# A change to a kernel

A Trainium2 kernel in Tile. Each change is traced through the code before it is run; then its result is given, and at the end why.

## The inputs

From the reference program:

~~~python
kernel_name = 'mk_seq_preln_d2_jaxref_r4_9938b0'
~~~

The reference program's inputs, by name, type and shape:

~~~text
L0_attn_x: float32 [4, 1024, 256]
L0_attn_W_qkv: float32 [256, 768]
L0_attn_W_out: float32 [256, 256]
L0_ffn_gate_w: float32 [256, 8]
L0_ffn_gate_b: float32 [8]
L0_ffn_rw1: float32 [8, 256, 512]
L0_ffn_rb1: float32 [8, 512]
L0_ffn_rw2: float32 [8, 256, 512]
L0_ffn_rb2: float32 [8, 512]
L0_ffn_rw3: float32 [8, 512, 256]
L0_ffn_rb3: float32 [8, 256]
L0_ffn_sw1: float32 [2, 256, 512]
L0_ffn_sb1: float32 [2, 512]
L0_ffn_sw2: float32 [2, 256, 512]
L0_ffn_sb2: float32 [2, 512]
L0_ffn_sw3: float32 [2, 512, 256]
L0_ffn_sb3: float32 [2, 256]
L1_attn_wq: float32 [256, 256]
L1_attn_bq: float32 [256]
L1_attn_wk: float32 [256, 256]
L1_attn_bk: float32 [256]
L1_attn_wv: float32 [256, 256]
L1_attn_bv: float32 [256]
L1_attn_wo: float32 [256, 256]
L1_attn_bo: float32 [256]
L1_attn_gamma: float32 [256]
L1_attn_beta: float32 [256]
L1_ffn_gate_w: float32 [256, 8]
L1_ffn_experts: float32 [8, 256, 256]
~~~

## The kernel

This version passes the check below. Parts that the changes do not touch are left out, as marked.

~~~python
from contextlib import ExitStack
import concourse.bass as bass
import concourse.tile as tile
from concourse import mybir
from concourse._compat import with_exitstack
from concourse.masks import make_identity
F32 = mybir.dt.float32
F32R = mybir.dt.float32r
BF16 = mybir.dt.bfloat16
I32 = mybir.dt.int32
U32 = mybir.dt.uint32
AF = mybir.ActivationFunctionType
ALU = mybir.AluOpType
AX = mybir.AxisListType
PSUM = bass.MemoryType.PSUM
P = 128
D = 256
NB = 4
S = 1024
NT = NB * S // P
UT = 4
UN = UT * P
NU = NT // UT
H = 16
DH = 16
WIN = 64
E = 8
FF = 512
NF = FF // P
CAP = S // E
EPS = 1e-5
CLIP = 1e-6
NEG = -1e30
# ... lines 34 to 67 left out
):
    nc = tc.nc
    mm = nc.tensor.matmul
    const = ctx.enter_context(tc.tile_pool(name="const", bufs=1))
    small = ctx.enter_context(tc.tile_pool(name="small", bufs=3))
    work = ctx.enter_context(tc.tile_pool(name="work", bufs=3))
    psa = ctx.enter_context(tc.tile_pool(name="psa", bufs=3, space=PSUM))
    psb = ctx.enter_context(tc.tile_pool(name="psb", bufs=1, space=PSUM))
    def two_banks():
        return psa.tile([P, 1024], F32, tag="two", name="two")
    def acc_bank():
        return psb.tile([P, 512], F32, tag="acc", name="acc")
    def misc_bank():
        return psb.tile([P, 512], F32, tag="misc", name="misc")
    def one_bank():
        turns.append(0)
        return acc_bank() if len(turns) % 2 else misc_bank()
# ... lines 85 to 88 left out
    for i in range(NT):
        xt = const.tile([P, D], F32, tag=f"x{i}", name=f"x{i}")
        nc.sync.dma_start(out=xt, in_=x_rows[i * P : (i + 1) * P, :])
        x_t.append(xt)
    ident = const.tile([P, P], F32, tag="ident", name="ident")
    make_identity(nc, ident)
    identb = const.tile([P, P], BF16, tag="identb", name="identb")
    make_identity(nc, identb)
    eps_t = const.tile([P, 1], F32, tag="eps", name="eps_t")
    nc.vector.memset(eps_t, EPS)
    dsel = const.tile([P, P], F32, tag="dsel", name="dsel")
# ... lines 100 to 103 left out
        compare_op=ALU.not_equal,
        fill=1.0,
        base=-DH,
        pattern=[[-32, 4], [0, 32]],
        channel_multiplier=1,
    )
    minus_row = const.tile([P, 1], F32, tag="minus_row", name="minus_row")
    nc.vector.tensor_reduce(minus_row, dsel, AX.X, ALU.max, negate=True)
    mv_all = const.tile([P, NT, 2], F32, tag="mv_all", name="mv_all")
    rstd_all = const.tile([P, NT], F32, tag="rstd_all", name="rstd_all")
    def note(i: int):
        st = small.tile([P, 6], F32, tag="st", name="st")
        nc.vector.bn_stats(st, x_t[i])
        nc.vector.bn_aggr(mv_all[:, i, :], st)
    def roots(i0: int, i1: int):
        std = small.tile([P, NT], F32, tag="std", name="std")
        nc.scalar.activation(std[:, i0:i1], mv_all[:, i0:i1, 1], AF.Sqrt, bias=eps_t)
        nc.vector.reciprocal(rstd_all[:, i0:i1], std[:, i0:i1])
    def normalise(*args, **kw):
        for _ in normalise_steps(*args, **kw):
            pass
    def normalise_steps(
        u: int, xnT, base: int, each=None, into=None, bank=one_bank
    ):
        for j in range(UT):
            i = u * UT + j
            xn = into(i) if into else work.tile([P, D], F32, tag="xn", name="xn")
            nc.vector.tensor_scalar(
                xn, x_t[i], mv_all[:, i, 0:1], rstd_all[:, i : i + 1], ALU.subtract, ALU.mult
            )
            if each is not None:
                each(i, xn)
            tp = bank()
            for kc in range(2):
                nc.tensor.transpose(tp[:, kc * P : (kc + 1) * P], xn[:, kc * P : (kc + 1) * P], ident)
            nc.scalar.copy(
                xnT[:, :, (i - base) * P : (i - base + 1) * P],
                tp[:, : 2 * P].rearrange("p (k t) -> p k t", k=2),
            )
            yield
    with ExitStack() as lc:
        wpool = lc.enter_context(tc.tile_pool(name="a0_w", bufs=1))
        pool = lc.enter_context(tc.tile_pool(name="a0", bufs=2))
        ST = S // P
        WK = WIN + P
        wv_t = wpool.tile([P, 2, D], F32, name="wv0_t")
# ... lines 150 to 153 left out
        with tc.tile_pool(name="a0_raw", bufs=1) as rpool:
            for n in range(2):
                w_raw = rpool.tile([P, 2, D], F32, name=f"w_raw{n}")
# ... lines 157 to 160 left out
                w_t = wpool.tile([P, 2, D], F32, name=f"wqk_t{n}")
                for kc in range(2):
                    for j in range(2):
                        half = slice(j * P, (j + 1) * P)
                        (nc.vector if j else nc.gpsimd).tensor_copy(
                            w_t[:, kc, half].rearrange("p (r g d) -> p g r d", r=4, d=DH),
                            w_raw[:, kc, half].rearrange("p (g r d) -> p g r d", r=4, d=DH),
                        )
                wqk_t.append(w_t)
        wo_t = wpool.tile([P, 2, D], F32, name="wo0_t")
        nc.scalar.dma_start(out=wo_t, in_=w_out.rearrange("(k p) e -> p k e", p=P))
        mask_q = wpool.tile([P, 2, WK], BF16, name="mask_q")
        nc.gpsimd.memset(mask_q, 0.0)
        nc.gpsimd.affine_select(
            out=mask_q, in_=mask_q, compare_op=ALU.is_ge, fill=NEG,
            base=-1, pattern=[[0, 2], [1, WK]], channel_multiplier=-1,
        )
        nc.gpsimd.affine_select(
            out=mask_q, in_=mask_q, compare_op=ALU.is_ge, fill=NEG,
            base=WIN, pattern=[[0, 2], [-1, WK]], channel_multiplier=1,
        )
        low_rows = wpool.tile([P, 1], F32, name="low_rows")
        spread = wpool.tile([P, P], F32, name="spread")
        nc.gpsimd.memset(spread, 0.0)
        nc.gpsimd.affine_select(
            out=spread.rearrange("p (r c) -> p r c", r=4)[:, :, :DH],
            in_=spread.rearrange("p (r c) -> p r c", r=4)[:, :, :DH],
            compare_op=ALU.not_equal, fill=1.0,
            base=0, pattern=[[-32, 4], [-1, DH]], channel_multiplier=1,
        )
        nc.vector.tensor_reduce(low_rows, spread, AX.X, ALU.max)
        q_buf, k_buf = [], []
        for n in range(2):
            q = wpool.tile([P, 4, S], F32, name=f"qT{n}")
            nc.gpsimd.memset(q[:, 1::2], 0.0)
            q_buf.append(q)
            k = wpool.tile([P, 4, S], F32, name=f"kT{n}")
            nc.gpsimd.memset(k[:, 1::2], 0.0)
            nc.vector.tensor_scalar(k[:, 1::2], k[:, 1::2], minus_row, None, ALU.add)
            k_buf.append(k)
        vals = {}
        def project(u: int):
            b, uu = divmod(u, S // UN)
            ahead = list(range((u + 1) * UT, (u + 4) * UT)) if u in (1, 4) else []
            xnT = pool.tile([P, 2, UN], F32, tag="xnT", name="xnT_a0")
            yield from normalise_steps(u, xnT, u * UT, bank=misc_bank)
            cols = slice(uu * UN, (uu + 1) * UN)
            q, k = q_buf[b % 2], k_buf[b % 2]
            for n in range(2):
                for j in range(2):
                    ps = two_banks()[:, :UN]
                    for kc in range(2):
                        mm(
                            ps,
                            lhsT=wqk_t[n][:, kc, j * P : (j + 1) * P],
# ... lines 216 to 219 left out
                    if n:
# ... lines 221 to 223 left out
                        high = pool.tile([P, UN], F32, tag="high", name="high")
                        nc.scalar.copy(high, ps)
                    else:
                        high = q[:, 2 * j, cols]
                        nc.scalar.activation(high, ps, AF.Copy, scale=DH**-0.5)
                    for r in range(4):
                        nc.sync.dma_start(
                            out=(k if n else q)[32 * r : 32 * r + DH, 2 * j + 1, cols],
                            in_=high[32 * r + DH : 32 * r + 32],
                        )
# ... lines 234 to 237 left out
            for jp in range(UT // 2):
                ps = two_banks()
                for jj in range(2):
                    j = 2 * jp + jj
                    for kc in range(2):
                        mm(
                            ps[:, jj * 512 : jj * 512 + D],
                            lhsT=xnT[:, kc, j * P : (j + 1) * P],
# ... lines 246 to 249 left out
                for jj in range(2):
                    v = pool.tile([P, H, 32], F32, tag="v0", name="v0", bufs=11)
# ... lines 252 to 265 left out
        def products(mask, lo: int, n: int, gp: int, left, l0: int, right, r0: int):
            scs = [two_banks(), two_banks()]
            banks = [scs[r // 2][:, (r % 2) * 512 : (r % 2) * 512 + 2 * WK] for r in range(4)]
            parts = [bk.rearrange("p (g c) -> p g c", g=2)[:, :, lo : lo + n] for bk in banks]
            if mask is not None:
                for part in parts:
                    mm(
                        part, lhsT=identb, rhs=mask[:, :, lo : lo + n], start=True, stop=False,
                        skip_group_check=True,
                    )
            rows = 32 if mask is None else DH
            for gg in range(2):
                g = 2 * gp + gg
                for r in range(4):
                    mm(
                        parts[r][:, gg, :],
                        lhsT=left[32 * r : 32 * r + rows, g, l0 : l0 + P],
                        rhs=right[32 * r : 32 * r + rows, g, r0 : r0 + n],
                        start=(mask is None and gg == 0),
                        stop=(gg == 1),
                        skip_group_check=True,
                    )
            return [
                sc.rearrange("p (r c) -> p r c", r=2)[:, :, : 2 * WK].rearrange(
                    "p r (g c) -> p r g c", g=2
                )[:, :, :, lo : lo + n]
                for sc in scs
            ]
        tops = {}
        def maxima(i: int, gp: int):
            b, t = divmod(i, ST)
            lo = 0 if t else WIN
            q, k = q_buf[b % 2], k_buf[b % 2]
            scs = products(mask_q, lo, WK - lo, gp, q, t * P, k, t * P - WIN + lo)
            if gp == 0:
                tops[i] = small.tile([P, 4, 4], F32, tag="top0", name="top0")
            for ab in range(2):
                nc.vector.tensor_reduce(
                    tops[i][:, 2 * ab : 2 * ab + 2, 2 * gp : 2 * gp + 2], scs[ab], AX.X, ALU.max
                )
        def put_maxima(i: int):
            b, t = divmod(i, ST)
            ps = misc_bank()
            nc.tensor.transpose(ps[:H, :P], tops.pop(i).rearrange("p r g -> p (r g)"), ident)
            topT = small.tile([H, P], F32, tag="topT", name="topT")
            nc.vector.tensor_copy(topT, ps[:H, :P])
            for r in range(4):
                nc.sync.dma_start(
                    out=q_buf[b % 2][32 * r + DH : 32 * r + DH + 1, :, t * P : (t + 1) * P],
                    in_=topT[4 * r : 4 * r + 4, :],
                )
        def weigh(i: int, gp: int):
            b, t = divmod(i, ST)
            n = WK if t < ST - 1 else P
            scs = products(None, 0, n, gp, k_buf[b % 2], t * P, q_buf[b % 2], t * P)
            pt = pool.tile([P, 4, 2, WK], F32, tag=f"pT{gp}", name=f"pT{gp}", bufs=3)
            for ab in range(2):
                nc.scalar.activation(pt[:, 2 * ab : 2 * ab + 2, :, :n], scs[ab], AF.Exp)
            heads = pt.rearrange("p r g c -> p (r g) c")
            nc.gpsimd.affine_select(
                out=heads[:, :, :P], in_=heads[:, :, :P], compare_op=ALU.is_ge, fill=0.0,
                base=0, pattern=[[0, 8], [1, P]], channel_multiplier=-1,
            )
            nc.gpsimd.affine_select(
                out=heads[:, :, WIN:n], in_=heads[:, :, WIN:n], compare_op=ALU.is_ge, fill=0.0,
                base=-1, pattern=[[0, 8], [-1, n - WIN]], channel_multiplier=1,
            )
            return pt
        def sums(i: int, gp: int, pt, before, oT_ps):
            for gg in range(2):
                g = 2 * gp + gg
                for r in range(4):
                    mm(
                        oT_ps[32 * r : 32 * r + 32, g * P : (g + 1) * P],
                        lhsT=vals[i][:, 4 * g + r, :],
                        rhs=pt[:, r, gg, :P],
                        start=True,
                        stop=(before is None),
                        skip_group_check=True,
                    )
                if before is None:
                    continue
                for r in range(4):
                    mm(
                        oT_ps[32 * r : 32 * r + 32, g * P : g * P + WIN],
                        lhsT=vals[i - 1][:, 4 * g + r, :],
                        rhs=before[:, r, gg, P:],
                        start=False,
                        stop=True,
                        skip_group_check=True,
                    )
        def put_out(i: int, oT):
# ... lines 358 to 361 left out
            rec = small.tile([P, H, 1], F32, tag="rec0", name="rec0")
            nc.vector.reciprocal(rec[:, :, 0], by_head[:, :, DH])
            c = pool.tile([P, D], F32, tag="ctx", name="ctx0")
# ... lines 365 to 374 left out
            cT = pool.tile([P, 2, P], F32, tag="cT", name="cT0")
# ... lines 376 to 382 left out
        AHEAD = 3
        outs, between = [], []
        def some(n: int):
            for _ in range(n):
                jobs = outs or between
                if jobs and next(jobs[0], jobs) is jobs:
                    jobs.pop(0)
# ... lines 390 to 404 left out
        for i in range(NT + 1):
# ... lines 406 to 430 left out
            if i:
                oT = work.tile([P, 512], F32, tag="oT", name="oT0", bufs=2)
# ... lines 433 to 437 left out
    def paced(ins, other):
        tc.add_manual_dep(
            ins,
            other.name,
            mybir.DependencyInfo(mybir.DependencyClass.Sync, mybir.DependencyReason.DATA),
            reason="pace",
        )
    fc = ctx.enter_context(ExitStack())
    fpool = fc.enter_context(tc.tile_pool(name="f1_w", bufs=1))
    fdram = fc.enter_context(tc.tile_pool(name="f1_d", bufs=1, space=bass.MemoryType.DRAM))
    GB = 2
    GE = GB * E
    TB = S // P
    GT = GB * TB
    gw1 = fpool.tile([P, 2, E], F32, name="gw1")
    nc.sync.dma_start(out=gw1, in_=gate1_w.rearrange("(k p) e -> p k e", p=P))
    expert_no_i = fpool.tile([P, E], I32, name="expert_no_i")
    nc.gpsimd.iota(expert_no_i, pattern=[[1, E]], base=0, channel_multiplier=0)
    expert_no = fpool.tile([P, 1, E], F32, name="expert_no")
    nc.vector.tensor_copy(expert_no[:, 0, :], expert_no_i)
    first_slot = fpool.tile([P, 1, E], F32, name="first_slot")
    nc.vector.tensor_scalar(first_slot, expert_no, float(CAP), -1.0, ALU.mult, ALU.add)
    place1_i = fpool.tile([P, 1], I32, name="place1_i")
    nc.gpsimd.iota(place1_i, pattern=[[0, 1]], base=1, channel_multiplier=1)
    place1 = fpool.tile([P, 1], F32, name="place1")
    nc.vector.tensor_copy(place1, place1_i)
    gates = fpool.tile([P, NT, E], F32, name="gates")
    xn_d = [fdram.tile([S, D], F32, name=f"xn_d{b}") for b in range(NB)]
    y_d = [fdram.tile([E * CAP + 1, D], F32, name=f"y_d{b}") for b in range(NB)]
    rank_d = [fdram.tile([S * E, 1], F32, name=f"rank_d{b}") for b in range(GB)]
    none = fpool.tile([P, S * E // P], F32, name="none")
# ... lines 469 to 475 left out
    ones1 = fpool.tile([P, P], F32, name="ones1")
    nc.gpsimd.memset(ones1, 1.0)
    ffn0 = ExitStack()
    with ExitStack() as lc:
        wpool = ffn0.enter_context(tc.tile_pool(name="f0_w", bufs=1))
        spool = ffn0.enter_context(tc.tile_pool(name="f0_s", bufs=2))
        pool = ffn0.enter_context(tc.tile_pool(name="f0", bufs=2))
        f0pool = pool
        SPARE = 4
        kept = ExitStack()
        kpool = kept.enter_context(tc.tile_pool(name="f0_k", bufs=1))
        xnT = wpool.tile([P, 2, NT * P], F32, name="xnT_f0")
        dram = fc.enter_context(tc.tile_pool(name="f0_d", bufs=1, space=bass.MemoryType.DRAM))
        NE = E + 2
        BT = 2 * P
        NTILE = 2 * NT + E - 1
        PAIRS = (NTILE - E - 1) // 2
        NBLK = NTILE - PAIRS
# ... lines 494 to 499 left out
        xs_d = dram.tile([NTILE * P, D], F32, name="xs_d")
        ys_d = dram.tile([NTILE * P, D], F32, name="ys_d")
        gw = wpool.tile([P, 2, E], F32, name="gw")
        nc.sync.dma_start(out=gw, in_=gate0_w.rearrange("(k p) e -> p k e", p=P))
        gb = wpool.tile([P, E], F32, name="gb")
        nc.gpsimd.dma_start(out=gb, in_=gate0_b.partition_broadcast(P))
        sb3_b = wpool.tile([P, D], F32, name="sb3_b")
        for k in range(2):
            t = pool.tile([P, D], F32, tag="yr0", name="sb3_k", bufs=7)
# ... lines 509 to 514 left out
        down_i = wpool.tile([P, E], I32, name="down_i")
        nc.gpsimd.iota(down_i, pattern=[[-1, E]], base=E, channel_multiplier=0)
        down = wpool.tile([P, 1, E], F32, name="down")
        nc.vector.tensor_copy(down[:, 0, :], down_i)
        before_m = wpool.tile([P, P], BF16, name="before_m")
# ... lines 520 to 524 left out
        ones_b = wpool.tile([P, P], BF16, name="ones_b")
        nc.gpsimd.memset(ones_b, 1.0)
        full_i = wpool.tile([P, NT], I32, name="full_i")
        nc.gpsimd.iota(full_i, pattern=[[P, NT]], base=0, channel_multiplier=0)
        full = wpool.tile([P, 1, NT], F32, name="full")
        nc.vector.tensor_copy(full[:, 0, :], full_i)
        blk_i = wpool.tile([P, NBLK], I32, name="blk_i")
# ... lines 532 to 535 left out
        blk = wpool.tile([P, NBLK, 1], F32, name="blk")
        nc.vector.tensor_copy(blk[:, :, 0], blk_i)
        number = wpool.tile([P, 1, E], F32, name="number")
        nc.vector.tensor_scalar(number, down, -1.0, float(E), ALU.mult, ALU.add)
        picked = [wpool.tile([P, NT, E], F32, name=f"picked{k}") for k in range(2)]
        weight = [fpool.tile([P, NT, 1], F32, name=f"weight{k}") for k in range(2)]
        marks = wpool.tile([P, NT, E], BF16, name="marks")
        logits = wpool.tile([P, NT, E], F32, name="logits")
# ... lines 544 to 565 left out
        def choose():
            def t2(name):
                return small.tile([P, NT, 1], F32, tag=f"{name}_g", name=name)
            def wide(a):
                return a.to_broadcast([P, NT, E])
# ... lines 571 to 574 left out
            pr = wpool.tile([P, NT, E], F32, name="pr")
# ... lines 576 to 580 left out
            for k in range(2):
                v.tensor_reduce(weight[k][:, :, 0], pr, AX.X, ALU.max)
                eq = wpool.tile([P, NT, E], F32, tag="by_expert", name=f"eq{k}")
# ... lines 584 to 591 left out
        def kept_rows(i: int):
            xn_all.append(kpool.tile([P, D], F32, name=f"xn_kept{i}"))
            return xn_all[i]
        def load_expert(epool, w1, w2, w3):
            w1_t = epool.tile([P, 2, FF], F32, tag="w1", name="w1_t")
            nc.sync.dma_start(out=w1_t, in_=w1.rearrange("(k p) f -> p k f", p=P))
            w2_t = epool.tile([P, 2, FF], F32, tag="w2", name="w2_t")
            nc.sync.dma_start(out=w2_t, in_=w2.rearrange("(k p) f -> p k f", p=P))
            w3_t = epool.tile([P, NF, D], F32, tag="w3", name="w3_t")
            nc.sync.dma_start(out=w3_t, in_=w3.rearrange("(f p) d -> p f d", p=P))
            return w1_t, w2_t, w3_t
        def shared(*args):
            for _ in shared_steps(*args):
                pass
        def shared_steps(e: int, weights, u: int):
            w1_t, w2_t, w3_t = weights
            cols = slice(u * UN, (u + 1) * UN)
            glu = f0pool.tile([P, NF, UN], F32, tag="glu", name="glu")
            for f in range(NF):
# ... lines 611 to 620 left out
                act = f0pool.tile([P, UN], F32, tag="act", name="act", bufs=3)
# ... lines 622 to 650 left out
        for n, (rb, sb) in enumerate(((rb1, sb1), (rb2, sb2))):
            b_raw = wpool.tile([NE, FF], F32, name=f"b_raw{n}")
# ... lines 653 to 655 left out
        first = load_expert(spool, sw1[0], sw2[0], sw3[0])
        zeros = wpool.tile([P, 1, D], F32, name="zeros")
# ... lines 658 to 664 left out
        for u in range(NU):
            normalise(u, xnT, 0, into=kept_rows)
            gate(u)
            if u == 0:
                for n, b_raw in enumerate(b_raws):
# ... lines 670 to 676 left out
                    bt = wpool.tile([P, NF, NE], F32, name=f"bT{n}")
# ... lines 678 to 701 left out
        pos = wpool.tile([P, NT + 1, E], F32, name="pos")
        nc.vector.tensor_copy(pos, pos_ps)
        v = nc.vector
        over = wpool.tile([P, E, NT], F32, tag="by_expert", name="over")
# ... lines 706 to 711 left out
        tiles = wpool.tile([P, 2, E], F32, name="tiles")
# ... lines 713 to 716 left out
        single = wpool.tile([P, E], F32, name="single")
# ... lines 718 to 722 left out
        for step in (1, 2, 4, 8):
            sums = wpool.tile([P, 2 * E], F32, name=f"ends{step}")
# ... lines 725 to 727 left out
        gap = wpool.tile([P, 1], F32, name="gap")
# ... lines 729 to 731 left out
        begins = wpool.tile([P, 2, E], F32, name="begins")
        v.tensor_tensor(begins.rearrange("p o e -> p (o e)"), ends, lens, ALU.subtract)
        v.tensor_scalar(begins, begins, float(P), None, ALU.mult)
        paired = wpool.tile([P, 1, E], F32, name="paired")
# ... lines 736 to 738 left out
        behind = wpool.tile([P, NT, E], F32, tag="by_expert", name="behind")
# ... lines 740 to 746 left out
        for k in range(2):
            v.tensor_tensor(picked[k], picked[k], pos[:, :NT, :], ALU.mult)
            slot_f = wpool.tile([P, NT], F32, name=f"slot_f{k}")
            v.tensor_reduce(slot_f, picked[k], AX.X, ALU.add)
            slot = fpool.tile([P, NT], I32, name=f"slot{k}")
            v.tensor_copy(slot, slot_f)
            slots.append(slot)
        ended = wpool.tile([P, NBLK, 2 * E], F32, name="ended")
# ... lines 755 to 760 left out
        owner = wpool.tile([P, NBLK, 1], F32, name="owner")
        v.tensor_reduce(owner[:, :, 0], ended, AX.X, ALU.add)
        v.tensor_scalar(owner, owner, 2.0 * E - 1.0, None, ALU.min)
        lone = wpool.tile([P, NBLK, 1], F32, name="lone")
        v.tensor_scalar(lone, owner, float(E), -float(E), ALU.is_ge, ALU.mult)
        v.tensor_tensor(owner, owner, lone, ALU.add)
        past = wpool.tile([P, NBLK, E], F32, name="past")
        owner_i = wpool.tile([P, NBLK], I32, name="owner_i")
# ... lines 769 to 776 left out
        for n in range(2):
            bb = wpool.tile([P, NF, NBLK], F32, name=f"b_blk{n}")
            for f in range(NF):
                by_e = pool.tile([P, NBLK, E], F32, tag="by_e", name="by_e", bufs=1)
# ... lines 781 to 807 left out
        epool = lc.enter_context(tc.tile_pool(name="f0_e", bufs=3))
        bpool = lc.enter_context(tc.tile_pool(name="f0_b", bufs=2))
        for t0, nt, n in order:
# ... lines 811 to 816 left out
            b3_t = bpool.tile([P, 1, D], F32, tag="b3", name="b3_t")
# ... lines 818 to 820 left out
            xb = bpool.tile([P, 2, D], F32, tag="xb", name="xb", bufs=2)
# ... lines 822 to 832 left out
            xbT = bpool.tile([P, 2, BT], F32, tag="xbT", name="xbT")
# ... lines 834 to 836 left out
            glu = pool.tile([P, NF, BT], F32, tag="glu", name="glu_b")
            fs = 512 // cols
            for f0 in range(0, NF, fs):
# ... lines 840 to 851 left out
                for ff in range(fs):
                    f = f0 + ff
                    act = pool.tile([P, BT], F32, tag="act", name="act_b", bufs=3)
# ... lines 855 to 878 left out
            yb = bpool.tile([P, 2, D], F32, tag="yb", name="yb")
# ... lines 880 to 888 left out
    def wait(n: int):
        for _ in range(n):
            yield 0
    def gate_steps(i0: int, i1: int, bank, lag: int):
        std = small.tile([P, NT], F32, tag="std", name="std")
# ... lines 894 to 898 left out
        for t in range(i0, i1):
            xn = gpool.tile([P, D], F32, tag="xng", name="xng", bufs=4)
# ... lines 901 to 908 left out
        for j in range(0, i1 - i0, 2):
# ... lines 910 to 915 left out
            xT = gpool.tile([P, 4, P], F32, tag="xTg", name="xTg")
# ... lines 917 to 939 left out
    def share_steps(g: int, bank, lag: int):
        mine = gates[:, g * GT : (g + 1) * GT, :]
        by_seq = mine.rearrange("p (b t) e -> p b t e", b=GB)
        for _ in range(8):
            part = small.tile([P, GB, E], F32, tag="part", name="part")
# ... lines 945 to 952 left out
            rc = small.tile([P, GB, 1, E], F32, tag="rc", name="rc")
            nc.vector.reciprocal(rc[:, :, 0, :], ps[:, :GE].rearrange("p (b e) -> p b e", b=GB))
            nc.vector.tensor_tensor(by_seq, by_seq, rc.to_broadcast([P, GB, TB, E]), ALU.mult)
            rsum = small.tile([P, GT, 1], F32, tag="rsum", name="rsum")
# ... lines 957 to 960 left out
    def choose_steps(g: int, bank, chosen, after):
        by_tile = gpool.tile([P, TB, GE], F32, tag="by_tile", name="by_tile", bufs=1)
# ... lines 963 to 967 left out
        cur = gpool.tile([GE, S], F32, tag="cur", name="cur")
# ... lines 969 to 976 left out
        top_v = gpool.tile([GE, CAP], F32, tag="top_v", name="top_v", bufs=1)
        top_i = gpool.tile([GE, CAP], U32, tag="top_i", name="top_i", bufs=1)
        for k in range(CAP // 8):
# ... lines 980 to 984 left out
            if k < CAP // 8 - 1:
                nxt = gpool.tile([GE, S], F32, tag="cur", name="cur")
# ... lines 987 to 991 left out
        top_f = gpool.tile([GE, CAP], F32, tag="top_f", name="top_f", bufs=1)
# ... lines 993 to 996 left out
        slot_gate = gpool.tile([P, GE], F32, tag="slot_gate", name="slot_gate", bufs=1)
        nc.vector.tensor_copy(slot_gate, ps[:, :GE])
        slot_tok = gpool.tile([P, GE], F32, tag="slot_tok", name="slot_tok", bufs=1)
        nc.vector.tensor_copy(slot_tok, ps[:, GE : 2 * GE])
        slot_row = gpool.tile([P, GE], I32, tag="slot_row", name="slot_row", bufs=1)
# ... lines 1002 to 1005 left out
    def experts_on(g: int, pool, chosen, w_all, beside=None):
        slot_gate, _, slot_row = chosen[g]
        rows = {}
        def gather(m: int):
            for n in (2 * m, 2 * m + 1):
                xg = rows[n] = pool.tile([P, D], F32, tag="xg", name="xg", bufs=6)
                nc.gpsimd.indirect_dma_start(
                    out=xg[:, :],
                    out_offset=None,
                    in_=xn_d[g * GB + n // E][:, :],
                    in_offset=bass.IndirectOffsetOnAxis(ap=slot_row[:, n : n + 1], axis=0),
                )
        def product(m: int, xgT):
# ... lines 1019 to 1028 left out
            for h in range(2):
                b, e = divmod(2 * m + h, E)
                yg = pool.tile([P, D], F32, tag="yg", name="yg", bufs=4)
# ... lines 1032 to 1039 left out
        for m in range(GE // 2 + 1):
            if m < GE // 2:
# ... lines 1042 to 1049 left out
                xgT = pool.tile([P, 4, P], F32, tag="xgT", name="xgT", bufs=3)
# ... lines 1051 to 1058 left out
    def back(g: int, rank, order: str, queue, rows):
        def t3(name):
            return gpool.tile([P, GT, E], F32, tag=name, name=name, bufs=1)
        key = t3("key")
        nc.vector.tensor_scalar(key, rank, float(E), None, ALU.mult)
        nc.vector.tensor_tensor(key, key, expert_no.to_broadcast([P, GT, E]), ALU.add)
        best = gpool.tile([P, GT, 1], F32, tag="best", name="best", bufs=1)
# ... lines 1066 to 1069 left out
        taken = gpool.tile([P, GT], F32, tag="taken", name="taken", bufs=1)
        nc.vector.tensor_scalar(taken, best[:, :, 0], E - 0.5, None, ALU.is_gt)
        src_f = gpool.tile([P, GT], F32, tag="src_f", name="src_f", bufs=1)
# ... lines 1073 to 1077 left out
        src_row = gpool.tile([P, GT], I32, tag="src_row", name="src_row", bufs=1)
        nc.vector.tensor_copy(src_row, src_f)
        for j in range(GT):
# ... lines 1081 to 1083 left out
            yr = rows.tile([P, D], F32, tag=f"yr{g}", name="yr", bufs=8)
# ... lines 1085 to 1092 left out
    def read_ranks():
        rank = gpool.tile([P, GT, E], F32, tag="rank", name="rank", bufs=1)
        for b in range(GB):
            nc.sync.dma_start(
                out=rank[:, b * TB : (b + 1) * TB, :],
                in_=rank_d[b].rearrange("(t p e) o -> p t (e o)", p=P, e=E),
            )
        return rank
    chosen = {}
    with ExitStack() as lc:
        wpool = lc.enter_context(tc.tile_pool(name="a1_w", bufs=1, side="right"))
        apool = lc.enter_context(tc.tile_pool(name="a1_e", bufs=2, side="right"))
        dram = lc.enter_context(tc.tile_pool(name="a1_d", bufs=2, space=bass.MemoryType.DRAM))
        HN = S // H
        HU = UN // HN
        NP = NT
        RING = 4
        TOGETHER = (3, 7, 11, 15, 19, 23, 27, 29, 30, 31)
        wv_t = wpool.tile([P, 2, D], F32, name="wv_t")
        nc.sync.dma_start(out=wv_t, in_=wv.rearrange("(k p) e -> p k e", p=P))
        wqk_t = []
        for n, w in enumerate((wq, wk)):
            w_raw = apool.tile([P, 2, D], F32, tag="split", name=f"w1_raw{n}")
            nc.sync.dma_start(out=w_raw, in_=w.rearrange("(k p) e -> p k e", p=P))
            w_t = wpool.tile([P, 2, D], F32, name=f"w1_t{n}")
# ... lines 1118 to 1123 left out
        b_raw = wpool.tile([4, P], F32, name="b1_raw")
# ... lines 1125 to 1131 left out
        b_col = wpool.tile([P, 4], F32, name="b1_col")
        nc.vector.tensor_copy(b_col, ps[:, :4])
        nc.vector.tensor_scalar(b_col[:, :2], b_col[:, :2], DH**-0.5, None, ALU.mult)
        bv_b = wpool.tile([P, 1, 8, DH], F32, name="bv_b")
# ... lines 1136 to 1140 left out
        HR = 4 * DH
        q_ring, k_ring, top_ring = [], [], []
        def rings(wpool, pairs: int, tops: int):
            for _ in range(pairs):
                n = len(q_ring)
                q_ring.append(wpool.tile([P, S], F32R, name=f"q_st{n}"))
                k_ring.append(wpool.tile([P, S], F32R, name=f"k_st{n}"))
            for _ in range(tops):
                st = wpool.tile([P, S], F32R, name=f"top_st{len(top_ring)}")
                nc.vector.memset(st.bitcast(F32), 0.0)
                top_ring.append(st)
        rings(wpool, 2, 1)
        minus = wpool.tile([P, P], F32R, name="minus")
# ... lines 1154 to 1158 left out
        def project(u: int):
            xnT = normed[u] = apool.tile([P, 2, UN], F32, tag="xnT", name="xnT_a1", bufs=1)
            for jp in range(UT // 2):
                xns = []
                for i in (u * UT + 2 * jp, u * UT + 2 * jp + 1):
                    xn = work.tile([P, D], F32, tag="xn", name="xn")
# ... lines 1165 to 1180 left out
            for n, w_t in enumerate(wqk_t):
# ... lines 1182 to 1191 left out
                split = apool.tile([P, 2, 2, UN], F32R, tag="split", name="split")
# ... lines 1193 to 1200 left out
                d = dram.tile([HU, 2, DH, H, HN], F32, tag=f"halves{n}", name=f"halves{n}")
# ... lines 1202 to 1209 left out
        def values(u: int):
            xnT = normed.pop(u)
            v_t = pool.tile([P, HU, 8, 32], F32, tag="v_t", name="v_t")
# ... lines 1213 to 1234 left out
        def load(p: int):
            u, i = divmod(p, UT)
            q_st, k_st = q_ring[p % RING].bitcast(F32), k_ring[p % RING].bitcast(F32)
            for hh in range(2):
# ... lines 1239 to 1241 left out
                for m in range(2):
                    row = HR * hh + 2 * DH * m
                    nc.sync.dma_start(out=q_st[row : row + 2 * DH], in_=q_d)
                    for row in (row, row + DH):
                        nc.sync.dma_start(
                            out=k_st[row : row + DH], in_=k_d[DH * m : DH * m + DH]
                        )
        def maxima(p: int, j: int, kk: int, tops):
            q_st, k_st = q_ring[p % RING], k_ring[p % RING]
            sc = two_banks().rearrange("p (h c) -> p h c", h=2)
            for hh in range(2):
                rows = slice(HR * hh, HR * hh + HR)
                mm(
                    sc[:, hh],
                    lhsT=q_st[rows, j * P : (j + 1) * P],
                    rhs=k_st[rows, kk * 512 : (kk + 1) * 512],
                    start=True,
                    stop=True,
                )
            newest["vector"] = nc.vector.tensor_reduce(tops[:, :, j, kk], sc, AX.X, ALU.max).ins
        def max_rows(p: int, tops):
            top = small.tile([P, 2 * 8], F32, tag="top", name="top")
# ... lines 1264 to 1268 left out
            split = small.tile([16, 2, P], F32R, tag="top_split", name="top_split")
# ... lines 1270 to 1273 left out
            d = dram.tile([2, 2, S], F32, tag="tops_d", name="tops_d", bufs=3)
# ... lines 1275 to 1283 left out
        def scores(p: int, k: int, rp: int):
# ... lines 1285 to 1297 left out
            pt = pool.tile([P, 1024], F32, tag="pT", name="pT", bufs=6)
            newest["scalar"] = nc.scalar.activation(pt, sc, AF.Exp).ins
            return pt
        def sums(p: int, k: int, hh: int, pts, oT_ps):
            n = 2 * p + hh
            for r in range(4):
                newest["tensor"] = mm(
                    oT_ps[32 * r : 32 * r + 32, hh * D : (hh + 1) * D],
                    lhsT=vals[n // HU][:, n % HU, k, :],
                    rhs=pts[r // 2][:, hh * 512 + (r % 2) * D : hh * 512 + (r % 2 + 1) * D],
                    start=(k == 0 and hh == 0),
                    stop=(k == 7),
                    skip_group_check=True,
                ).ins
        ys = []
        def put_out(i: int, oT):
# ... lines 1314 to 1319 left out
            rec = small.tile([P, 4, 4, 1], F32, tag="rec1", name="rec1")
            nc.vector.reciprocal(rec[:, :, :, 0], by_chunk[:, :, :, DH])
            c = pool.tile([P, D], F32, tag="ctx", name="ctx")
# ... lines 1323 to 1333 left out
            cT = pool.tile([P, 2, P], F32, tag="cT", name="cT")
# ... lines 1335 to 1339 left out
            y = pool.tile([P, D], F32, tag="y", name="y", bufs=5)
# ... lines 1341 to 1351 left out
        def finish(i0: int, ys):
            n = len(ys)
            lag = 2 if i0 + n < NT else 0
            mv = small.tile([P, 4, 2], F32, tag="mv1", name="mv1")
            for j in range(n):
                st = small.tile([P, 6], F32, tag="st", name="st")
# ... lines 1358 to 1361 left out
            std = small.tile([P, 4], F32, tag="std1", name="std1")
            nc.scalar.activation(std[:, :n], mv[:, :n, 1], AF.Sqrt, bias=eps_t)
            yield from wait(lag)
            rstd = small.tile([P, 4], F32, tag="rstd1", name="rstd1")
# ... lines 1366 to 1387 left out
        def then(f):
            f()
            yield 0
        def chose():
            aside.append(ranks())
        def ranks():
            slot_tok = chosen[0][1]
            at = gpool.tile([P, GB, E], F32, tag="at", name="at", bufs=1)
# ... lines 1396 to 1399 left out
            at_i = gpool.tile([P, GE], I32, tag="at_i", name="at_i", bufs=1)
# ... lines 1401 to 1413 left out
        AHEAD = 12
        KT = 8
        outs, projects, between, gating, sort, aside = [], [], [], [], [], []
        def step(jobs) -> int:
            while jobs:
                did = next(jobs[0], None)
                if did is not None:
                    return did
                jobs.pop(0)
            return 0
        def some(idle: bool):
            with ExitStack() as behind:
                for ins in newest.values():
                    behind.enter_context(tc.issue_after(ins))
                step(between)
                step(aside)
                if step(outs) or step(projects) or step(gating) or idle:
                    step(sort)
        def all_of(jobs):
            while jobs:
                step(jobs)
        top_parts = {}
        def maxima_step(m: int, kk: int):
            p, j = divmod(m, KT)
            if p >= NP:
                return
            if j == 0 and kk == 0:
                top_parts[p] = small.tile([P, 2, KT, 2], F32, tag="tops", name="tops")
            maxima(p, j, kk, top_parts[p])
            if j == KT - 1 and kk == 1:
                max_rows(p, top_parts.pop(p))
        pools = {"yr": f0pool}
        landing, whole = [], []
        def fetch(i: int, k: int, behind=None):
            yr = pools["yr"].tile([P, D], F32, tag="yr0", name="yr0", bufs=7)
            ga = nc.gpsimd.indirect_dma_start(
                out=yr[:, :],
                out_offset=None,
                in_=ys_d[:, :],
                in_offset=bass.IndirectOffsetOnAxis(ap=slots[k][:, i : i + 1], axis=0),
            )
            if behind is not None:
                paced(ga.ins, behind)
            landing.append((i, k, yr))
        def take(lag: int):
            while len(landing) > lag:
                i, k, yr = landing.pop(0)
                nc.vector.scalar_tensor_tensor(
                    x_t[i], yr, weight[k][:, i, :], x_t[i], ALU.mult, ALU.add
                )
                if k:
                    whole.append(i)
        def note_some():
            for i in [i for i in whole if i < UT * shared_units]:
                note(i)
                whole.remove(i)
        def fetches():
            note_some()
            yield 0
            for i, k in to_fetch:
                fetch(i, k, newest["scalar"])
                yield from wait(2)
                take(2)
                note_some()
            yield from wait(4)
            take(0)
            note_some()
            roots(3 * UT, NT)
# ... lines 1482 to 1517 left out
        gpool = fc.enter_context(tc.tile_pool(name="f1", bufs=2))
        w2pool = lc.enter_context(tc.tile_pool(name="a1_w2", bufs=1))
        pool = lc.enter_context(tc.tile_pool(name="a1", bufs=2))
        rings(w2pool, RING - 2, 1)
        wo_t = w2pool.tile([P, 2, D], F32, name="wo_t")
        nc.sync.dma_start(out=wo_t, in_=wo.rearrange("(k p) e -> p k e", p=P))
        rows_b = []
        for n, a in enumerate((gamma, beta, bo)):
            t = w2pool.tile([P, D], F32, name=f"rows_b{n}")
# ... lines 1527 to 1536 left out
        before, oT_ps = None, None
        for s in range(NP * KT + 1):
# ... lines 1539 to 1560 left out
            if k == 0 and s:
                oT = work.tile([P, 4, 2, HN], F32, tag="oT", name="oT1", bufs=2)
# ... lines 1563 to 1571 left out
    with ExitStack() as lc:
        wpool = lc.enter_context(tc.tile_pool(name="f2_w", bufs=1))
        pool = lc.enter_context(tc.tile_pool(name="f2", bufs=2))
        w_all = wpool.tile([P, E, 2, D], F32, name="w_all")
        nc.sync.dma_start(out=w_all, in_=experts.rearrange("e (k p) f -> p e k f", p=P))
        place_i = wpool.tile([P, S], I32, name="place_i")
        nc.gpsimd.iota(place_i, pattern=[[1, S]], base=0, channel_multiplier=0)
        place = wpool.tile([P, S], F32, name="place")
        nc.gpsimd.tensor_copy(place, place_i)
        slot_i = wpool.tile([P, GE], I32, name="slot_i")
        nc.gpsimd.iota(slot_i, pattern=[[0, GE]], base=1, channel_multiplier=1)
        slot_col = wpool.tile([P, GE, GE], BF16, name="slot_col")
# ... lines 1584 to 1587 left out
        def run(job):
            for _ in job:
                pass
# ... lines 1591 to 1600 left out
        def hot_rows(e: int):
            slot_tok = chosen[1][1]
            for n in (2 * e, 2 * e + 1):
                hot = pool.tile([P, S], BF16, tag="hot", name="hot", bufs=3)
# ... lines 1605 to 1614 left out
        rankT = wpool.tile([GE, S], F32, name="rankT")
# ... lines 1616 to 1621 left out
        rank = gpool.tile([P, GT, E], F32, tag="rank", name="rank", bufs=1)
        nc.scalar.copy(rank.rearrange("p n e -> p (n e)"), ps[:, : GT * E])
        back(1, rank, "tb", nc.sync, pool)
_INS = [
# ... lines 1626 to 1633 left out
_OUTS = [((NB, S, D), "float32")]
def kernel(**inputs):
# ... lines 1636 to 1642 left out
    for name in _INS:
        a = _np.ascontiguousarray(inputs[name])
        arrays[f"in_{name}_dram"] = a
        args.append(nc.dram_tensor(f"in_{name}_dram", a.shape, _mybir.dt.from_np(a.dtype), kind="ExternalInput").ap())
    for i, (shape, dtype) in enumerate(_OUTS):
        dt = _mybir.dt.from_np(_np.dtype(dtype))
        args.append(nc.dram_tensor(f"out_{i}_dram", shape, dt, kind="ExternalOutput").ap())
# ... lines 1650 to 1655 left out
~~~

## The check

Each version is built for the chip and then run in the instruction-level simulator with its race detector on. The run must end, and the outputs must be finite and agree with the reference within bounds. A version can fail by a data race, a semaphore race, a deadlock, NaN or inf, wrong values, a read of memory that it has not written, or a refusal by the build. The simulator fills memory that was never written with NaN and refuses most reads of bytes that still belong to an earlier tile. Tile gives a tile its slot at its first write; tiles of one tag take their slots in the order in which the code first writes them, while other ready work may be reordered; a deadlock over slots is found when the kernel is built.

## Change 1, to the kernel above

~~~diff
--- before.py
+++ after.py
@@ -169,16 +169,15 @@
                 wqk_t.append(w_t)
         wo_t = wpool.tile([P, 2, D], F32, name="wo0_t")
         nc.scalar.dma_start(out=wo_t, in_=w_out.rearrange("(k p) e -> p k e", p=P))
-        mask_q = wpool.tile([P, 2, WK], BF16, name="mask_q")
+        mask_q = wpool.tile([P, 1, P], F32, name="mask_q")
         nc.gpsimd.memset(mask_q, 0.0)
-        nc.gpsimd.affine_select(
-            out=mask_q, in_=mask_q, compare_op=ALU.is_ge, fill=NEG,
-            base=-1, pattern=[[0, 2], [1, WK]], channel_multiplier=-1,
-        )
-        nc.gpsimd.affine_select(
-            out=mask_q, in_=mask_q, compare_op=ALU.is_ge, fill=NEG,
-            base=WIN, pattern=[[0, 2], [-1, WK]], channel_multiplier=1,
-        )
+        for h in range(2):
+            for base, sign in ((WIN * h - 1, 1), (WIN - WIN * h, -1)):
+                rows = slice(0, P) if h == 0 else slice(WIN, P)
+                nc.gpsimd.affine_select(
+                    out=mask_q[rows], in_=mask_q[rows], compare_op=ALU.is_ge, fill=NEG,
+                    base=base, pattern=[[0, 1], [sign, P]], channel_multiplier=-sign,
+                )
         low_rows = wpool.tile([P, 1], F32, name="low_rows")
         spread = wpool.tile([P, P], F32, name="spread")
         nc.gpsimd.memset(spread, 0.0)
@@ -263,46 +262,64 @@
                 for t in ahead:
                     note(t)
                 roots((u + 1) * UT, (u + 4) * UT)
-        def products(mask, lo: int, n: int, gp: int, left, l0: int, right, r0: int):
+        def products(n: int, gp: int, i: int):
+            b, t = divmod(i, ST)
             scs = [two_banks(), two_banks()]
-            banks = [scs[r // 2][:, (r % 2) * 512 : (r % 2) * 512 + 2 * WK] for r in range(4)]
-            parts = [bk.rearrange("p (g c) -> p g c", g=2)[:, :, lo : lo + n] for bk in banks]
-            if mask is not None:
-                for part in parts:
-                    mm(
-                        part, lhsT=identb, rhs=mask[:, :, lo : lo + n], start=True, stop=False,
-                        skip_group_check=True,
-                    )
-            rows = 32 if mask is None else DH
             for gg in range(2):
                 g = 2 * gp + gg
                 for r in range(4):
+                    rows = slice(32 * r, 32 * r + 32)
+                    c = (r % 2) * 512 + gg * WK
                     mm(
-                        parts[r][:, gg, :],
-                        lhsT=left[32 * r : 32 * r + rows, g, l0 : l0 + P],
-                        rhs=right[32 * r : 32 * r + rows, g, r0 : r0 + n],
-                        start=(mask is None and gg == 0),
+                        scs[r // 2][:, c : c + n],
+                        lhsT=k_buf[b % 2][rows, g, t * P : t * P + P],
+                        rhs=q_buf[b % 2][rows, g, t * P : t * P + n],
+                        start=(gg == 0),
                         stop=(gg == 1),
                         skip_group_check=True,
                     )
             return [
                 sc.rearrange("p (r c) -> p r c", r=2)[:, :, : 2 * WK].rearrange(
                     "p r (g c) -> p r g c", g=2
-                )[:, :, :, lo : lo + n]
+                )[:, :, :, :n]
                 for sc in scs
             ]
         tops = {}
         def maxima(i: int, gp: int):
             b, t = divmod(i, ST)
-            lo = 0 if t else WIN
             q, k = q_buf[b % 2], k_buf[b % 2]
-            scs = products(mask_q, lo, WK - lo, gp, q, t * P, k, t * P - WIN + lo)
+            scs = [two_banks(), two_banks()]
+            for gg in range(2):
+                g = 2 * gp + gg
+                for h in range(2):
+                    first = (t - 1) * P + WIN * (h + 1)
+                    for r in range(4):
+                        bank = scs[r // 2][WIN * h : WIN * h + WIN]
+                        c = (r % 2) * 512 + gg * P
+                        for c0, n, key in (
+                            [(c, P, first)] if first >= 0 else [(c, WIN, 0), (c + WIN, WIN, 0)]
+                        ):
+                            mm(
+                                bank[:, c0 : c0 + n],
+                                lhsT=q[32 * r : 32 * r + DH, g, t * P + WIN * h : t * P + WIN * h + WIN],
+                                rhs=k[32 * r : 32 * r + DH, g, key : key + n],
+                                start=(gg == 0 and c0 == c),
+                                stop=(gg == 1),
+                                skip_group_check=True,
+                            )
             if gp == 0:
                 tops[i] = small.tile([P, 4, 4], F32, tag="top0", name="top0")
+            masked = pool.tile([P, 4, 2, P], F32, tag="masked", name="masked")
             for ab in range(2):
-                nc.vector.tensor_reduce(
-                    tops[i][:, 2 * ab : 2 * ab + 2, 2 * gp : 2 * gp + 2], scs[ab], AX.X, ALU.max
-                )
+                nc.vector.tensor_tensor(
+                    masked[:, 2 * ab : 2 * ab + 2],
+                    scs[ab].rearrange("p (r c) -> p r c", r=2)[:, :, : 2 * P].rearrange(
+                        "p r (g c) -> p r g c", g=2
+                    ),
+                    mask_q.rearrange("p (o g) c -> p o g c", o=1).to_broadcast([P, 2, 2, P]),
+                    ALU.add,
+                )
+            nc.vector.tensor_reduce(tops[i][:, :, 2 * gp : 2 * gp + 2], masked, AX.X, ALU.max)
         def put_maxima(i: int):
             b, t = divmod(i, ST)
             ps = misc_bank()
@@ -317,7 +334,7 @@
         def weigh(i: int, gp: int):
             b, t = divmod(i, ST)
             n = WK if t < ST - 1 else P
-            scs = products(None, 0, n, gp, k_buf[b % 2], t * P, q_buf[b % 2], t * P)
+            scs = products(n, gp, i)
             pt = pool.tile([P, 4, 2, WK], F32, tag=f"pT{gp}", name=f"pT{gp}", bufs=3)
             for ab in range(2):
                 nc.scalar.activation(pt[:, 2 * ab : 2 * ab + 2, :, :n], scs[ab], AF.Exp)
~~~

### Trace

1. The diff, in order.
   - Hunk 1: `mask_q` goes from BF16 `[P, 2, 192]` to F32 `[P, 1, 128]`. Its two selects become four, over `rows` of 0..127 for h=0 and 64..127 for h=1.
   - Hunk 2a: `products` loses its mask and its q-by-k use. It keeps k-by-q with 32 rows, on two `two` tiles.
   - Hunk 2b: `maxima` gets its own matmuls, in query halves of 64 and 128 keys each. They write four PSUM banks, at columns `(r % 2) * 512 + gg * P`.
   - Hunk 2c: a new tag `masked` `[P, 4, 2, P]` F32 in `a0`, an add from PSUM plus mask, then one reduce into `tops`.
   - Hunk 3: `weigh` calls `products(n, gp, i)`.

2. Key geometry. `first = (t - 1) * P + WIN * (h + 1)`. For t=3: h=0 gives 320 = 384-64, and h=1 gives 384. For t=7, h=1, the keys are 896..1023, inside S. Column c of half h is therefore key tP - 64 + 64h + c. The old mask kept old column x where x > p and x <= p + 64. With x = c + 64h, half 0 needs p < c <= p + 64, and half 1 needs p - 64 < c <= p. Each half's 128 columns cover its rows' windows.

3. Does the mask hold those two bands? `affine_select` keeps `in_` where the test holds and writes `fill` elsewhere, as the old mask's use of `is_ge` with NEG shows. Trips:
   - h=0, (-1, 1), rows 0..127: keep where -1 - p + c >= 0, so c > p.
   - h=0, (64, -1), rows 0..127: keep where c <= p + 64.
   - h=1, (63, 1), rows 64..127: keep where c >= p - 63, with p the absolute partition.
   - h=1, (0, -1), rows 64..127: keep where c <= p.

   Rows 0..63 are right: row 10 keeps 11..74. Rows 64..127 pass through all four, and each call reads `mask_q[rows]` back, so a NEG is never restored to 0. Row 64 must satisfy c > 64 and c <= 64, and row 127 must satisfy c > 127: nothing is left.

4. Might the partition be counted from the start of the slice instead? Then, with p' = p - 64, the h=1 tests are 63 - p' + c >= 0 (always true) and c <= p', while the h=0 pass already demanded c > p' + 64. Empty again. On either reading all 128 columns of rows 64..127 are -1e30.

5. What does that do to the maxima? `masked` = score + (-1e30) in fp32. An ordinary score is absorbed, so `tops[i]` is about -1e30 on partitions 64..127, for all 16 heads and every tile. That is finite. `put_maxima` transposes it and DMAs `topT` into `q_buf` row 32r + 16, columns t*P + 64 .. t*P + 127 among them.

6. Is that value harmless later? `weigh` multiplies 32 rows, including row 32r + 16 of k. For odd g, k is memset to 0 and `minus_row` is added. `base=-DH`, `pattern=[[-32, 4], [0, 32]]` and `fill=1.0` mark partitions 16 + 32r, and `negate=True` makes them -1. The DMA from `high` fills only rows 32r .. 32r+15, so the -1 survives. The even g's copy lies in lines left out; odd g suffices. The PSUM entry becomes s + (-1)(-1e30), about 1e30. `AF.Exp` of that overflows to +inf.

7. Do the selects after the exp remove it? They zero entries where query < key or query is 64 or more past the key. For key partition 70 and query column 70, 0 + 70 - 70 >= 0 is kept. So +inf stays in `pt` at legitimate places. `sums` multiplies it with `vals` and accumulates: an inf in the denominator column and inf or NaN in the value columns. `rec0` of inf is 0, and inf * 0 is NaN. Parts of `put_out` are left out, but inf already stands in `pt` and `oT_ps`.

8. Could something stop it earlier: the new matmuls' banks? r picks bank r of the four (`scs[r // 2]`, half `r % 2`), so different row tiles keep to different banks. Within a bank, h=0 writes quadrants 0-1 and h=1 quadrants 2-3. `start` at gg=0 clears the bank only for the quadrants written, as the Trainium skill's PSUM page states; gg=1 then finds clear bits at columns 128..255 and overwrites. The bank offset plus 256 columns stays under 512. Closed.

9. The t=0, h=0 case: `first` = -64, giving two matmuls with keys 0..63, at c with start and at c+64 without. The second lands on clear bits and overwrites. Columns 0..63 stand for keys that do not exist but carry real scores, and row 10 keeps 11..63 of them. That can only alter the subtracted maximum, which cancels in the ratio; all bytes are written. No fault at ordinary score sizes.

10. Operand legality. lhsT is q rows 32r..32r+15 with 64 columns; rhs is k on the same partitions; the output starts at partition 0 or 64, a start the TensorE page permits. The add has one PSUM input and one SBUF input, within the PSUM page's limit for VectorE. Shapes: `scs[ab]` view `[P, 2, 2, 128]`, broadcast mask `[P, 2, 2, 128]`, slice of `masked` `[P, 2, 2, 128]`; the reduce yields `[P, 4, 2]`, matching `tops[i][:, :, 2gp:2gp+2]`.

11. Slots and space. `maxima` still takes two `two` tiles of three slots, both released after the adds, as the reduces released them before. `masked` has two slots and each is read by the reduce that follows at once, so no cycle appears. It adds 2 × 4096 bytes, less 256 saved on the mask (768 to 512). The total is not formed here.

12. `products` in `weigh`: column `(r % 2) * 512 + gg * 192`, n of 192 or 128, with start at gg=0: the same addresses as the former call with lo=0. The returned view `[:, :, :, :n]` matches. Closed.

13. Weighing: the empty mask on rows 64..127 is certain on every schedule and reaches `Exp` as about 1e30 from the first attention tile. It produces inf rather than merely wrong finite numbers, so non-finite values come ahead of a value mismatch. The remaining risks are an unseen space limit or a builder rule on 64-wide tiles, neither supported by the printed lines. The forecast is inf and NaN.

Verdict before the run: it produces NaN or inf (chance of passing: 3 in 100).

### Result

The version produced NaN or inf.

~~~text
NonfiniteError: dt.float32@two_555_set:[[1024, 128], [512, 2], [1, 384]]_acted has 32768 nonfinite elements, 33.33333333333333%
~~~

## Trying a fix

Steps 3 to 6 found it. The message's 32768 of 128 × 2 × 384 elements is 64 query columns in each 192-column group, for both `gg` and every partition: the queries of rows 64..127. Their mask needs only the h=1 band, never intersected with h=0's.

~~~diff
--- before.py
+++ after.py
@@ -171,8 +171,8 @@
         nc.scalar.dma_start(out=wo_t, in_=w_out.rearrange("(k p) e -> p k e", p=P))
         mask_q = wpool.tile([P, 1, P], F32, name="mask_q")
-        nc.gpsimd.memset(mask_q, 0.0)
-        for h in range(2):
+        for h in (1, 0):
+            rows = slice(0, P) if h else slice(0, WIN)
+            nc.gpsimd.memset(mask_q[rows], 0.0)
             for base, sign in ((WIN * h - 1, 1), (WIN - WIN * h, -1)):
-                rows = slice(0, P) if h == 0 else slice(WIN, P)
                 nc.gpsimd.affine_select(
                     out=mask_q[rows], in_=mask_q[rows], compare_op=ALU.is_ge, fill=NEG,
~~~

The h=1 band is drawn on all rows first, then rows 0..63 are cleared and receive the h=0 band. Row 64 keeps columns 1..64 and row 127 keeps 64..127. Every select starts at partition 0, so either way of counting partitions agrees. No bytes are added. The remaining risk is the first tile's surplus keys in the maximum, or a later fault that the infinities hid; a pass is likely. Chance of passing: 90 in 100.

The patched version passed the check.

The pass confirms that one band per half removes the infinities and that the surplus keys of the first tile stay within bounds on these inputs; the patched version was not run on a chip. The patch cures the fault and keeps the change whole. It adds no ordering device, only a second clearing of rows 0..63. It does not test how a select on `slice(WIN, P)` counts partitions, since its selects all start at partition 0.

## Why change 1 failed

Successive selects that read their own output intersect: a column survives only if every test keeps it, and a later test never restores a 0. This rule comes from the code, where `in_` and `out` are both `mask_q[rows]`. Before the change, both selects described one band for all 128 partitions, so their intersection was the window wanted. A chip would be harmed too, since the overflow is arithmetic (not run there).

The trace in hindsight. The forecast was right, by the real cause: steps 3, 5 and 6 decide it and hold in their result. Step 3's words "with p the absolute partition" are an assumption that the printed runs do not test, and should not be relied on. Counted from the slice start, row 64 would have to satisfy c > 64 and c <= 0 instead of "c > 64 and c <= 64". Step 4 covers that reading, and the row is empty on both. The doubt over the even g, which rested on left-out lines, is settled by the share of one third, which needs both g.

To carry over. When one mask is cut into partition halves, check that each half ends with its own band only, since successive selects intersect. Evaluate each base for a first and a last row, with the partition counted from the slice start as well as absolutely, or start the selects at partition 0, where the two agree.
